# A change to a kernel

A Trainium2 kernel in raw Bass. Each change is traced through the code before it is run; then its result is given, and at the end why.

## The inputs

From the reference program:

~~~python
kernel_name = 'mk_macaron_d1_jaxref_r4_9a4957'
~~~

The reference program's inputs, by name, type and shape:

~~~text
L0_attn_x: float32 [4, 1024, 256]
L0_attn_ln_w: float32 [256]
L0_attn_ln_b: float32 [256]
L0_attn_W_in: float32 [256, 1120]
L0_attn_conv_w: float32 [4, 1, 544]
L0_attn_conv_b: float32 [544]
L0_attn_A_log: float32 [64]
L0_attn_Dp: float32 [64]
L0_attn_dt_bias: float32 [64]
L0_attn_rms_w: float32 [512]
L0_attn_W_out: float32 [512, 256]
L0_ffn_router_w: float32 [8, 256]
L0_ffn_w1: float32 [8, 256, 512]
L0_ffn_w2: float32 [8, 512, 256]
~~~

## The kernel

This version passes the check below. Parts that the changes do not touch are left out, as marked.

~~~python
import math
from contextlib import ExitStack
import concourse.bass as bass
from concourse import mybir
F32, F16, U8 = mybir.dt.float32, mybir.dt.float16, mybir.dt.uint8
U32, I32 = mybir.dt.uint32, mybir.dt.int32
ALU = mybir.AluOpType
ACT = mybir.ActivationFunctionType
AX = mybir.AxisListType
ds = bass.ds
P = 128
B, T, D = 4, 1024, 256
E, HID = 8, 512
QT = P // B
NT = B * T // P
KD, KH = D // P, HID // P
HT = NT // 2
CAP = HT * P + P
TILES = (2 * HT * P + E * (P - 1)) // P
# ... lines 20 to 25 left out
DI, DS_, DC, NH = 512, 16, 4, 64
HP = DI // NH
# ... lines 28 to 32 left out
XIN, YB, HB = 8, 3, 3
ROW = 2 * D + 6
SPARE = TILES - 2 * HT
NTAKE = 4
NTAKES = -(-TILES // NTAKE)
# ... lines 38 to 49 left out
C_W = [P, P, QT, E, E, NS, NS, 2 * (NT + 1), 2 * TILES]
# ... lines 51 to 54 left out
def uses(ring, place):
    return len(range(place, TILES, ring))
def before_tile(ring, t):
    return t - ring if t >= ring else max(range(t % ring, TILES, ring))
# ... lines 59 to 66 left out
def build(nc, a, out):
    with ExitStack() as ctx:
# ... lines 69 to 93 left out
        ychosen = nc.dram_tensor("ychosen", (2 * NT * P + 2 * P * 2 * TILES, D), F32, kind="Internal").ap()
# ... lines 95 to 148 left out
        ysb = [carve(D) for p in range(YB)]
# ... lines 150 to 158 left out
        bd = carve(NH * B * HP)
# ... lines 160 to 208 left out
        def S(name):
            if name not in s:
                s[name] = sem(name)
            return s[name]
# ... lines 213 to 265 left out
        def route_dve(dve, r, chain):
# ... lines 267 to 275 left out
            def stats(g):
# ... lines 277 to 288 left out
            def norm(g):
# ... lines 290 to 383 left out
            stats(0)
            stats(1)
            yield ("stats", 1)
            if r:
                dve.wait_ge(S("m_intra"), NT)
            norm(0)
            low(0)
            for g in range(NG):
                if g + 2 < HG + 2:
                    stats(g + 2)
                    yield ("stats", g + 2)
                if g + 1 < NG:
                    norm(g + 1)
                    yield ("norm", g + 1)
# ... lines 398 to 411 left out
                if g == HG - 1:
                    for late in range(HG + 2, NG):
                        stats(late)
# ... lines 415 to 512 left out
                    m = pe.matmul(to[:, GT_ * E:(GT_ + 1) * E], ones16, row(o, j, E), start=j == 0, stop=j == GT_ - 1)
                m.then_inc(S("rank_ps"), 1)
            turned_rows(0)
            logits(0)
            for g in range(NG):
                ranks(g)
                yield ("ranks", g)
                if g == 0 and r:
                    pe.wait_ge(S("m_GT"), NT)
                    pe.wait_ge(S("m_x"), NT)
                if g + 1 < NG:
                    turned_rows(g + 1)
                    yield ("turned", g + 1)
                    logits(g + 1)
                    yield ("logits", g + 1)
        def route_pool(pool, r):
            g0 = r * NG
            if r == 0:
                pool.memset(mhalf[:, :], -0.5).then_inc(S("mhalf_set"), 1)
                pool.wait_ge(S("mhalf_set"), 1)
            def power_of(g):
                pool.wait_ge(S("var"), g0 + g + 1)
                hold(pool, "pool")
                pool.tensor_tensor(row(rstd, g, GT_), row(var, g, GT_), row(mhalf, g, GT_), ALU.pow).then_inc(S("rstd"), 1)
            def spare(p):
                hold(pool, "pool")
                for i in range(SPARE):
                    pool.dma_start(disp[p][E * CAP + i * P:E * CAP + (i + 1) * P, :], zrow[:, :]).then_inc(S(f"spare{p}"), 16)
            power_of(0)
            power_of(1)
            yield ("power", 1)
            if r == 0:
                pool.memset(zrow[:, :], 0.0).then_inc(S("zrow_set"), 1)
                pool.wait_ge(S("zrow_set"), 1)
                pool.wait_ge(S("const_in"), 48)
                hold(pool, "pool")
                pool.tensor_copy(tail(zrow)[:, 0:2], const(C_TOK)[:, 2 * NT:]).then_inc(S("zrow_set"), 1)
                pool.wait_ge(S("zrow_set"), 2)
                spare(0)
            for g in range(NG):
                if g + 2 < HG + 2:
                    power_of(g + 2)
                    yield ("power", g + 2)
                if g == HG:
                    for late in range(HG + 2, NG):
                        power_of(late)
                    if r == 0:
                        spare(1)
                    yield ("power", NG - 1)
                pool.wait_ge(S("slot"), g0 + g + 1)
                pool.wait_ge(S("lo"), 2 * g0 + pair(g, 1) + 1)
                pool.wait_ge(S("tok"), g0 + g + 1)
                hold(pool, "pool")
                for i in range(2 * GT_):
                    j = i // 2
                    pool.indirect_dma_start(disp[g // HG], bass.IndirectOffsetOnAxis(ap=sloti[g % HG][:, i:i + 1], axis=0),
                                            drow[g % HG][:, j * ROW:(j + 1) * ROW], None).then_inc(S(f"scat_{g % HG}"), 16)
                    yield ("sent", g, i)
        def pads(eng, q, experts):
            eng.wait_ge(S("zrow_set"), 2)
            eng.wait_ge(S("pad"), q + 1)
            for e in experts:
                at = eng.value_load(padi[q % 2][0:1, e:e + 1], min_val=0, max_val=(E - 1) * CAP + HT * P)
                eng.dma_start(disp[q % 2][ds(at, P), :], zrow[:, :]).then_inc(S("padded"), 16)
        LATE = 18
        def first_row(eng, words, q, t):
            if t % THREE == 0 or not words:
                words[0] = eng.value_load(tabi[q % 2][0:1, t // THREE:t // THREE + 1], min_val=0, max_val=UNITS ** THREE - 1)
            unit = words[0] >> (UNITS.bit_length() - 1) * (t % THREE)
            if t % THREE < THREE - 1:
                unit = unit & (UNITS - 1)
            reg = eng.alloc_register(f"row_{eng.engine.name}_{q}_{t}")
            eng.reg_add(reg, eng.to_reg(eng.snap(unit * P)), 0)
            return eng.snap(reg, donate=True, min_val=0, max_val=E * CAP + (SPARE - 1) * P)
        def pool_tail(q, t):
            return q % 2 == 1 and t >= XIN
        def rows_in(q, t):
            return sum(16 if pool_tail(j // TILES, j % TILES) else 32 for j in range(q * TILES + t + 1)
                       if j % TILES % XIN == t % XIN)
        def tails_in(q, t):
# ... lines 593 to 599 stand in the diff
                p, t = s // TILES, s % TILES
                q, n = 2 * r + p, 2 * r * TILES + s
                if t == 0:
                    if p == 0:
                        pads(sp, q, range(0, E, 2))
                    sp.wait_ge(S("table"), q + 1)
                at = first_row(sp, words, q, t)
                if t == 0:
                    sp.wait_ge(S("padded"), 16 * E * (q + 1))
                    sp.wait_ge(S(f"spare{p}"), 16 * SPARE)
                    for j in range(HG):
                        sp.wait_ge(S(f"scat_{j}"), 16 * 2 * GT_ * (q + 1))
                    if n == 0:
                        sp.wait_ge(S("stage_used"), XTH_FREE)
                if p or t >= XIN:
                    late, was = (q, t - XIN) if t >= XIN else (q - 1, before_tile(XIN, t))
                    sp.wait_ge(S("up"), late * TILES + was + 1)
                    sp.wait_ge(S("didx"), late * NTAKES + was // NTAKE + 1)
                i = t % XIN
                sp.dma_start(xTh[i].rearrange("p (c t) -> p c t", t=P), disp[p][ds(at, P), 0:2 * D], transpose=True)\
                    .then_inc(S(f"xin_{i}"), 16)
                if not pool_tail(q, t):
                    sp.dma_start(xtail[i], disp[p][ds(at, P), 2 * D:ROW]).then_inc(S(f"xin_{i}"), 16)
                if s in SP_TURNS and r == 0:
                    until(turns, SP_TURNS[s])
                if r and p and LATE <= t < LATE + HT:
                    if t == LATE:
# ... lines 627 to 633 stand in the diff
            for s in range(2 * TILES):
                q, t, n = 2 * r + s // TILES, s % TILES, 2 * r * TILES + s
                if t + XIN < TILES and pool_tail(q, t + XIN):
                    if t == 0:
                        pool.wait_ge(S("table"), q + 1)
                        pool.wait_ge(S("padded"), 16 * E * (q + 1))
                        for j in range(HG):
                            pool.wait_ge(S(f"scat_{j}"), 16 * 2 * GT_ * (q + 1))
                    at = first_row(pool, words, q, t + XIN)
                    pool.wait_ge(S("didx"), q * NTAKES + t // NTAKE + 1)
                    hold(pool, "pool")
                    pool.dma_start(xtail[t % XIN], disp[q % 2][ds(at, P), 2 * D:ROW])\
                        .then_inc(S(f"tail_in{t // NTAKE % 2}"), 16)
                pool.wait_ge(S("didx"), q * NTAKES + t // NTAKE + 1)
                pool.wait_ge(S("ysb"), n + 1)
                hold(pool, "pool")
                pool.indirect_dma_start(ychosen, bass.IndirectOffsetOnAxis(ap=didx[:, t % NIDX:t % NIDX + 1], axis=0),
                                        ysb[n % YB][:, :], None).then_inc(S(f"yst_{n % YB}"), 16)
                if s in POOL_AT:
                    until(routing, POOL_AT[s])
                if s in POOL_TURNS and r == 0:
# ... lines 655 to 661 stand in the diff
            base = {}
            def expert(s):
                p, t = s // TILES, s % TILES
                if t == 0:
                    pe.wait_ge(S("table"), 2 * r + p + 1)
                    pe.wait_ge(S("stage_used"), 2 * NCHUNK)
                if t % PACK == 0:
                    w = t // PACK
                    words[p, w] = pe.value_load(octi[p][0:1, w:w + 1], min_val=0, max_val=E ** PACK - 1)
                e = (words[p, t // PACK] >> (3 * (t % PACK))) & (E - 1)
                base[s] = pe.to_reg(pe.snap(e * STEP, min_val=0, max_val=(E - 1) * STEP))
            def places(s, offsets, at):
                regs = [pe.alloc_register(f"w_{r}_{s}_{at}_{o}") for o in offsets]
                for reg, o in zip(regs, offsets):
                    pe.reg_add(reg, base[s], at + o)
                return {o: pe.snap(reg, donate=True, min_val=at + o, max_val=at + o + (E - 1) * STEP,
                                   guaranteed_mod_val=0, out_of_modulus=2) - at for reg, o in zip(regs, offsets)}
            def chunk(where, o, n):
                return weights[:, ds(where[o], 2 * n)].bitcast(F16)
            def up(s):
                q, t, n = 2 * r + s // TILES, s % TILES, 2 * r * TILES + s
                pe.wait_ge(S(f"xin_{t % XIN}"), rows_in(q, t))
                if n >= 2:
                    pe.wait_ge(S("hr"), n - 1)
                x = xTh[t % XIN]
                where = places(s, [2 * (i * WN + c * HID + m * P) for m in range(KH) for c in range(KD) for i in range(2)],
                               AT + 2 * (P - 1))
                for m in range(KH):
                    o = up_ps(n)[:, m * P:(m + 1) * P]
                    for c in range(KD):
                        hi, lo = x[:, c * P:(c + 1) * P], x[:, (KD + c) * P:(KD + c + 1) * P]
                        for n_, (w, v) in enumerate((("h", hi), ("h", lo), ("l", hi))):
                            mm = pe.matmul(o, chunk(where, 2 * ("hl".index(w) * WN + c * HID + m * P), P), v,
                                           start=c == 0 and n_ == 0, stop=c == KD - 1 and n_ == 2)
                mm.then_inc(S("up"), 1)
            def down(s):
                n = 2 * r * TILES + s
                pe.wait_ge(S("hl"), n + 1)
                if n >= 2:
                    pe.wait_ge(S("ysb"), n - 1)
                where = places(s, [2 * ((2 + i) * WN + c * D) for c in range(KH) for i in range(2)], AT)
                for c in range(KH):
                    hi, lo = hh[n % HB][:, c * P:(c + 1) * P], hl[n % HB][:, c * P:(c + 1) * P]
                    for n_, (x, w) in enumerate(((hi, "h"), (hi, "l"), (lo, "h"))):
                        mm = pe.matmul(down_ps(n), x, chunk(where, 2 * ((2 + "hl".index(w)) * WN + c * D), D),
                                       start=c == 0 and n_ == 0, stop=c == KH - 1 and n_ == 2)
                mm.then_inc(S("down"), 1)
            for s in range(2 * TILES + 3):
                if s < 2 * TILES:
                    expert(s)
                if 1 <= s <= 2 * TILES:
                    up(s - 1)
                if s >= 3:
                    down(s - 3)
                if s - 1 in PE_AT:
                    until(routing, PE_AT[s - 1])
                if s - 1 in PE_TURNS and r == 0:
                    until(turns, PE_TURNS[s - 1])
        def up_ps(n):
            return banks[6 + n % 2]
        def down_ps(n):
            return banks[4 + n % 2][:, 0:D]
# ... lines 724 to 731 stand in the diff
            pads(act, 2 * r, range(1, E, 2))
            def relu(s):
                n = 2 * r * TILES + s
                if n == 0:
                    act.wait_ge(S("stage_used"), 4 * NCHUNK)
                act.wait_ge(S("up"), n + 1)
                if n >= 2:
                    act.wait_ge(S("hq"), n - 1)
                act.activation(hr[n % 2][:, :], up_ps(n)[:, :], ACT.Relu, scale=1.0 / WSCALE).then_inc(S("hr"), 1)
                act.wait_ge(S("hr"), n + 1)
                if n >= HB:
                    act.wait_ge(S("down"), n - HB + 1)
                act.activation(hh[n % HB][:, :], hr[n % 2][:, :], ACT.Square).then_inc(S("hh"), 1)
            def yout(s):
                n = 2 * r * TILES + s
                act.wait_ge(S("down"), n + 1)
                if n >= YB:
                    act.wait_ge(S(f"yst_{n % YB}"), 16 * (n // YB))
                act.activation(ysb[n % YB][:, :], down_ps(n), ACT.Copy).then_inc(S("ysb"), 1)
            for s in range(2 * TILES + 2):
                if s < 2 * TILES:
                    relu(s)
                if s >= 2:
                    yout(s - 2)
                if s in ACT_AT:
                    until(routing, ACT_AT[s])
                if s in ACT_TURNS and r == 0:
                    until(turns, ACT_TURNS[s])
                if PADS_AT <= s < PADS_AT + E:
                    pads(act, 2 * r + 1, [s - PADS_AT])
                late = s - TILES - LATE - 5
                if r and 0 <= late < HT and late % 4 == 0:
                    store_rows(act, late // 4)
# ... lines 765 to 771 stand in the diff
                if pool_tail(q, t0):
                    dve.wait_ge(S(f"tail_in{t0 // NTAKE % 2}"), tails_in(q, t0))
                for t in range(t0, t0 + w):
                    if not pool_tail(q, t):
                        dve.wait_ge(S(f"xin_{t % XIN}"), rows_in(q, t))
                    if q or t >= NIDX:
                        n = (q, t - NIDX) if t >= NIDX else (q - 1, before_tile(NIDX, t))
                        n = n[0] * TILES + n[1]
                        dve.wait_ge(S(f"yst_{n % YB}"), 16 * (n // YB + 1))
                b = q * NTAKES + t0 // NTAKE
                x = tails.rearrange("p (s c) -> p s c", c=3)[:, t0 % XIN:t0 % XIN + w]
                pl = place[b % 2]
                other, at, pad = pl[:, 0:w], pl[:, NTAKE:NTAKE + w], pl[:, 2 * NTAKE:2 * NTAKE + w]
                s = q % 2 * TILES + t0
                chain.link(dve.tensor_tensor(other, x[:, :, 2], tabf[q % 2][:, t0:t0 + w], ALU.not_equal))
                chain.link(dve.tensor_tensor(at, x[:, :, 0], other, ALU.add))
                chain.link(dve.tensor_tensor(pad, x[:, :, 1], const(C_PAD)[:, s:s + w], ALU.mult))
                dve.tensor_tensor(didx[:, t0 % NIDX:t0 % NIDX + w], at, pad, ALU.add).then_inc(S("didx"), 1)
            def low(n):
                dve.wait_ge(S("hr"), n + 1)
                if n >= 2:
                    dve.wait_ge(S("hl"), n - 1)
                dve.tensor_tensor(hq[n % 2][:, :], hr[n % 2][:, :], hr[n % 2][:, :], ALU.mult).then_inc(S("hq"), 1)
                dve.wait_ge(S("hq"), n + 1)
                dve.wait_ge(S("hh"), n + 1)
                if n >= HB:
                    dve.wait_ge(S("down"), n - HB + 1)
                dve.tensor_tensor(hl[n % HB][:, :], hq[n % 2][:, :], hh[n % HB][:, :], ALU.subtract).then_inc(S("hl"), 1)
            until(routing, ("split",))
            for s in range(2 * TILES):
                q, t = 2 * r + s // TILES, s % TILES
                low(2 * r * TILES + s)
                if t % NTAKE == 1:
                    take(q, t - 1)
                if s in DVE_AT:
                    until(routing, DVE_AT[s])
                if s in DVE_TURNS and r == 0:
                    until(turns, DVE_TURNS[s])
                if r and TILES + LATE - 2 <= s < TILES + LATE - 2 + HT:
                    combine(dve, s - (TILES + LATE - 2))
        def chosen(k):
            return ychosen[ds(k * (2 * P), 2 * P), :].rearrange("(p j) d -> p (j d)", j=2)
        def all_stored(eng, q):
            for p in range(YB):
                eng.wait_ge(S(f"yst_{p}"), 16 * len(range(p, (q + 1) * TILES, YB)))
        def combine_load(sp, k):
            if k >= NYL:
                sp.wait_ge(S("yl_used"), k - NYL + 1)
            sp.dma_start(yl[k % NYL], chosen(k)).then_inc(S(f"yl_{k % NYL}"), 16)
        def combine_sync(sp):
            all_stored(sp, 3)
            for k in range(HT, NT):
                combine_load(sp, k)
        def combine(dve, k):
            y = yl[k % NYL]
            dve.wait_ge(S(f"yl_{k % NYL}"), 16 * (k // NYL + 1))
            dve.scalar_tensor_tensor(out=Xk(k), in0=y[:, 0:D], scalar=row(wts, 2 * k, 1), in1=Xk(k),
                                     op0=ALU.mult, op1=ALU.add).then_inc(S("xhalf"), 1)
            dve.wait_ge(S("xhalf"), k + 1)
            dve.scalar_tensor_tensor(out=Xk(k), in0=y[:, D:2 * D], scalar=row(wts, 2 * k + 1, 1), in1=Xk(k),
                                     op0=ALU.mult, op1=ALU.add).then_inc(S("yl_used"), 1)
        def combine_dve(dve):
            for k in range(HT, NT):
                combine(dve, k)
        def store_rows(act, g):
            n = NT // 8
            act.wait_ge(S("yl_used"), n * (g + 1))
            for b in range(B):
                act.dma_start(out[b].rearrange("(k t) d -> t k d", t=QT)[:, g * n:(g + 1) * n, :],
                              X[b * QT:(b + 1) * QT, g * n * D:(g + 1) * n * D].rearrange("t (k d) -> t k d", d=D))\
                    .then_inc(S("stored"), 16)
        def store_out(act):
            for g in range(4, 8):
                store_rows(act, g)
            act.wait_ge(S("stored"), 16 * B * 8)
        def vc(i, j=0, n=None):
            return vec[:, V_OFF[i] + j:V_OFF[i] + j + (n or V_W[i])]
        def heads(ap, n):
            return ap.unsqueeze(2).to_broadcast([ap.shape[0], NH, n])
        def by_head(ap):
# ... lines 852 to 866 left out
        FIRST, OVER, LAST = -5, -1, NT + 1
# ... lines 868 to 872 left out
        def mamba_dve(dve, routing, chain):
# ... lines 874 to 892 left out
            yield ("setup",)
# ... lines 894 to 896 left out
            def stats(k):
# ... lines 898 to 903 left out
            def norm(k):
# ... lines 905 to 910 left out
            def steps(k):
# ... lines 912 to 924 left out
            def conv(k):
# ... lines 926 to 928 left out
                for c in range(DC - 1):
# ... lines 930 to 935 left out
                    yield ("conv", k, c)
# ... lines 937 to 986 left out
                    .then_inc(S("m_M"), 1)
            def gate(k):
                p = k % 2
                dve.wait_ge(S("m_sum"), 16 * (k + 1))
                dve.wait_ge(S("m_gz"), k + 1)
                dve.tensor_tensor(G[:, :], yi[p][:, :], gz[p][:, :], ALU.mult).then_inc(S("m_G"), 1)
            for i in range(FIRST, LAST):
                if inside(i):
                    weighted(i)
                    carried(i)
                    faded(i)
                if inside(i + 2):
                    stats(i + 2)
                    yield ("stats", i + 2)
                if inside(i):
                    decays(i, 0)
                if inside(i - 1):
                    gate(i - 1)
                if inside(i):
                    decays(i, 1)
                if inside(i + 2):
                    norm(i + 2)
                    yield ("norm", i + 2)
                if inside(i):
                    decays(i, 2)
                    decays(i, 3)
                if inside(i + 1):
                    yield from conv(i + 1)
                if i == NT - 1:
                    until(routing, ("stats", 1))
                if inside(i):
                    gate_in(i)
                if inside(i + 1):
                    silu(i + 1)
                    masked(i + 1)
                    own_batch(i + 1)
                    yield ("masked", i + 1)
                if inside(i + 2):
                    steps(i + 2)
                    yield ("steps", i + 2)
                if inside(i + 1):
                    pairs(i + 1)
                    stepped(i + 1)
                if i == NT - 1:
                    until(routing, ("place", 0))
        def mamba_pool(pool, routing):
            pool.wait_ge(S("m_in"), 16 * 6)
            pool.memset(taps(1, QT, DC - 1), 0.0).then_inc(S("m_zeroed"), 1)
            def deviation(k):
                pool.wait_ge(S("m_va"), k + 1)
                hold(pool, "pool")
                pool.tensor_tensor(ma[:, 10:12], ma[:, 8:10], mhalf[:, 0:2], ALU.pow).then_inc(S("m_ra"), 1)
            def rms(k):
                pool.wait_ge(S("m_ss"), k + 1)
                hold(pool, "pool")
                pool.tensor_scalar(mss[:, 1:2], mss[:, 0:1], 1.0 / DI, 4.0 * EPS, ALU.mult, ALU.add)\
                    .then_inc(S("m_ms"), 1)
                pool.wait_ge(S("m_ms"), k + 1)
                after(pool, "m_x", k)
                hold(pool, "pool")
                pool.tensor_tensor(mss[:, 2:3], mss[:, 1:2], mhalf[:, 0:1], ALU.pow).then_inc(S("m_rr"), 1)
            def add_out(k):
                pool.wait_ge(S("m_x"), k + 1)
                pool.wait_ge(S("m_xm"), k + 1)
                pool.dma_start(Xk(k), xo[k % 2][:, :], accum_op=ALU.add).then_inc(S("m_xout"), 16)
            def add_carried(k):
                pool.wait_ge(S("m_yd"), k + 1)
                pool.wait_ge(S("m_yi"), k + 1)
                pool.dma_start(yi[k % 2][:, :], yc[:, :], accum_op=ALU.add).then_inc(S("m_car"), 16)
            def add_state(k):
                pool.wait_ge(S("m_hn"), k + 1)
                pool.wait_ge(S("m_Hd"), k + 1)
                pool.dma_start(Hs[:, :], hn[:, :], accum_op=ALU.add).then_inc(S("m_state"), 16)
            def add_turned(k):
                p = k % 2
                pool.wait_ge(S("m_yw"), 64 * (k + 1))
                pool.wait_ge(S("m_car"), 16 * (k + 1))
                pool.dma_start(yi[p][:, :], turned_y[p * P:(p + 1) * P, :], accum_op=ALU.add).then_inc(S("m_sum"), 16)
            def add_choice(k, j):
                pool.wait_ge(S("m_yg"), 2 * k + j + 1)
# ... lines 1067 to 1075 stand in the diff
                    add_choice(i + 3, 0)
                    yield ("choice", i + 3, 0)
                if inside(i + 2):
                    deviation(i + 2)
                    yield ("deviation", i + 2)
                if inside(i):
                    add_state(i)
                if inside(i - 1):
                    rms(i - 1)
# ... lines 1085 to 1090 stand in the diff
                    add_turned(i)
                if i == NT:
                    until(routing, ("sent", 0, 2 * GT_ - 1))
                if inside(i - 1):
                    add_out(i - 1)
        def mamba_sync(sp):
            def load(k):
                after(sp, "m_xsum", 32 * (k - 1))
                sp.dma_start(yg[k % 2][:, :], chosen(k)).then_inc(S(f"yg_{k % 2}"), 16)
            def spread(k):
                if k == 0:
                    sp.wait_ge(S("m_zeroed"), 2)
                sp.wait_ge(S("m_dtx"), k + 1)
                after(sp, "m_intra", k)
                for b in range(B):
                    sp.dma_start(bd[b * QT:(b + 1) * QT, b * DI:(b + 1) * DI], dtx[k % 2][b * QT:(b + 1) * QT, :])\
                        .then_inc(S("m_bd"), 16)
            def move(k):
                p = k % 2
                whole = turned_y[p * P:(p + 1) * P, :]
                after(sp, "m_sum", 16 * (k - 1))
                sp.wait_ge(S("m_y1"), k + 1)
                for j in range(4):
                    sp.dma_start(whole.rearrange("(b t) (j c) -> j t b c", b=B, j=4)[j],
                                 y1[j * QT:(j + 1) * QT, :].rearrange("t (b c) -> t b c", b=B)).then_inc(S("m_yw"), 16)
            sp.wait_ge(S("stage_used"), 4 * NCHUNK)
            sp.dma_start(upto[:, :], a["upto"]).then_inc(S("m_upto"), 16)
            all_stored(sp, 0)
            for i in range(FIRST, LAST):
                if i == OVER:
                    all_stored(sp, 1)
                if inside(i):
                    move(i)
                if inside(i + 5):
                    load(i + 5)
                    yield ("load", i + 5)
                if inside(i + 1):
                    spread(i + 1)
        def mamba_act(act, routing):
            act.wait_ge(S("m_in"), 16 * 6)
            act.wait_ge(S("m_alog"), 2)
            act.activation(negA[:, :], negA[:, :], ACT.Exp).then_inc(S("m_expA"), 1)
            act.wait_ge(S("table"), 2)
            for j in range(HG):
                act.wait_ge(S(f"scat_{j}"), 16 * 2 * GT_ * 2)
            yield ("setup",)
            def choices(k):
                p = k % 2
                act.wait_ge(S(f"yg_{p}"), 16 * (k // 2 + 1))
                for j in range(2):
                    act.activation(yg[p][:, j * D:(j + 1) * D], yg[p][:, j * D:(j + 1) * D], ACT.Identity,
                                   scale=row(wts, 2 * k + j, 1)).then_inc(S("m_yg"), 1)
            def sums(k):
                act.wait_ge(S("m_ep"), k + 1)
                after(act, "m_Hd", k)
                act.activation(ee[:, :], sums_ps, ACT.Exp, scale=1.0 / ASCALE).then_inc(S("m_ee"), 1)
            def decays(k, g):
                act.wait_ge(S("m_Lp"), 4 * k + g + 1)
                if g == 0:
                    after(act, "m_intra", k)
                act.activation(by_heads(g), banks[5 - g % 2][:, :].rearrange("p (t h) -> p h t", h=NH), ACT.Exp, scale=1.0 / ASCALE)\
                    .then_inc(S("m_L"), 1)
            def squares(k):
                act.wait_ge(S("m_G"), k + 1)
                act.activation(tz[:, :], G[:, :], ACT.Square, accum_out=mss[:, 0:1]).then_inc(S("m_ss"), 1)
            def turned_gate(k):
                act.wait_ge(S("m_GTp"), k + 1)
                after(act, "m_o", k)
                act.activation(GT[:, :], banks[1][:, :], ACT.Copy).then_inc(S("m_GT"), 1)
            def gate_in(k):
                act.wait_ge(S("m_z"), k + 1)
                after(act, "m_ss", k)
                after(act, "m_gz", k)
                act.activation(tz[:, :], banks[3][:, :], ACT.Tanh, scale=0.5).then_inc(S("m_tz"), 1)
            def shifted(k):
                act.wait_ge(S("m_shift"), 2 * (k + 1))
                act.activation(Xk(k), Xk(k), ACT.Identity, scale=ma[:, 12:13], bias=ma[:, 13:14]).then_inc(S("m_xm"), 1)
            def normed(k):
                act.wait_ge(S("m_xT"), k + 1)
                after(act, "m_z", k - 1)
# ... lines 1171 to 1185 left out
            def steps(k):
# ... lines 1187 to 1192 left out
            def factors(k):
# ... lines 1194 to 1197 left out
            def last_taps(k):
                p = k % 2
                act.wait_ge(S("m_U"), k) if k else act.wait_ge(S("m_zeroed"), 1)
# ... lines 1201 to 1211 left out
            def channels(k):
# ... lines 1213 to 1243 left out
            for i in range(FIRST, LAST):
# ... lines 1245 to 1248 left out
                if inside(i + 4):
                    choices(i + 4)
                    yield ("choices", i + 4)
# ... lines 1252 to 1258 left out
                if inside(i + 1):
                    sums(i + 1)
                    yield ("sums", i + 1)
                if inside(i):
                    gate_in(i)
                if inside(i + 2):
                    shifted(i + 2)
                    yield ("shifted", i + 2)
                    normed(i + 2)
                    last_taps(i + 2)
                    yield ("normed", i + 2)
# ... lines 1270 to 1273 left out
                if inside(i + 1):
                    tanh_conv(i + 1)
                    yield ("tanh", i + 1)
                if inside(i + 2):
                    steps(i + 2)
                    channels_bc(i + 2)
                    factors(i + 2)
                    yield ("factors", i + 2)
# ... lines 1282 to 1284 left out
                if inside(i + 2):
                    channels(i + 2)
                    yield ("channels", i + 2)
# ... lines 1288 to 1291 left out
        def mamba_pe(pe, routing):
# ... lines 1293 to 1302 left out
            def sums(k):
# ... lines 1304 to 1322 left out
                    rows = slice(r * B * DS_, (r + 1) * B * DS_)
                    m = pe.matmul(across[:, r * DI // 2:(r + 1) * DI // 2], cm[k % 2][rows, :], Hs[rows, :], start=True, stop=True)
                m.then_inc(S("m_inter"), 1)
            def decays(k, g):
                p = k % 2
                if g == 0:
                    after(pe, "m_x", k - 1)
                elif g == 1:
                    pe.wait_ge(S("m_dtx"), k + 1)
                else:
                    pe.wait_ge(S("m_L"), 4 * k + g - 1)
                for t in range(g * TG, (g + 1) * TG):
                    o = banks[5 - g % 2][:, (t - g * TG) * NH:(t - g * TG + 1) * NH]
                    for n in range(2):
                        m = pe.matmul(o, upto[:, t * P:(t + 1) * P], a16[p][:, n * NH:(n + 1) * NH], start=n == 0, stop=n == 1)
                m.then_inc(S("m_Lp"), 1)
            def state(k):
                pe.wait_ge(S("m_yi"), k + 1)
                pe.wait_ge(S("m_dtxw"), k + 1)
                pe.wait_ge(S("m_bt"), k + 1)
                for r in range(2):
                    m = pe.matmul(banks[7][r * B * DS_:(r + 1) * B * DS_, 0:DI // 2], bt[k % 2][:, :],
                                  dtxw[:, r * DI // 2:(r + 1) * DI // 2], start=True, stop=True)
                m.then_inc(S("m_sp"), 1)
            def gate_in(k):
                pe.wait_ge(S("m_yd"), k + 1)
                proj(banks[3][:, :], wz, DI, 0, k % 2, True).then_inc(S("m_z"), 1)
            def turned_gate(k):
                pe.wait_ge(S("m_G"), k + 1)
                if inside(k + 2):
                    pe.wait_ge(S("m_U"), k + 3)
                for j in range(NB):
                    m = pe.transpose(banks[1][:, j * P:(j + 1) * P], G[:, j * P:(j + 1) * P], ident)
                m.then_inc(S("m_GTp"), 1)
            def project_out(k):
                pe.wait_ge(S("m_GT"), k + 1)
                if inside(k + 1):
                    pe.wait_ge(S("m_L"), 4 * (k + 1) + 3)
                for j in range(NB):
                    m = pe.matmul(banks[5][:, 0:D], GT[:, j * P:(j + 1) * P], wo[:, j * D:(j + 1) * D],
                                  start=j == 0, stop=j == NB - 1)
                m.then_inc(S("m_o"), 1)
            def turned_norm(k):
                pe.wait_ge(S("m_xn"), k + 1)
                after(pe, "m_ee", k)
                for c in range(KD):
                    m = pe.transpose(banks[0][:, c * P:(c + 1) * P], xn[:, c * P:(c + 1) * P], ident)
                m.then_inc(S("m_xT"), 1)
            def project_steps(k):
                pe.wait_ge(S("m_xnT"), k + 1)
                after(pe, "m_v", k)
                proj(v_ps, wdt, NH, 0, k % 2, True, last=False)
                for n in range(3):
                    m = pe.matmul(v_ps, one[:, :], bias[:, n * NH:(n + 1) * NH], start=False, stop=n == 2)
                m.then_inc(S("m_dtp"), 1)
            def project_bc(k):
                pe.wait_ge(S("m_xnT"), k + 1)
                after(pe, "m_Ub", k)
                after(pe, "m_cb", k - 1)
                after(pe, "m_bt", k - 1)
                proj(banks[2][:, 0:P], wbc, P, 0, k % 2, False).then_inc(S("m_bcp"), 1)
            def project_in(k):
                pe.wait_ge(S("m_xnT"), k + 1)
                after(pe, "m_U", k)
                after(pe, "m_GT", k - 2)
                for j in range(NB):
                    m = proj(banks[1][:, j * P:(j + 1) * P], wx, DI, j * P, k % 2, False)
                m.then_inc(S("m_up"), 1)
            def intra(k):
                pe.wait_ge(S("m_bd"), 16 * B * (k + 1))
                after(pe, "m_y1", k)
                pe.wait_ge(S("m_yi"), k + 1)
                pe.wait_ge(S("m_M"), 4 * (k + 1))
                by_t = R[:, :].rearrange("p (h t) -> p h t", t=QT)
                by_b = bd[:, :].rearrange("p (b h e) -> p h b e", b=B, e=HP)
                for r in range(NH // 4):
                    for j in range(4):
                        h = j * (NH // 4) + r
                        m = pe.matmul(banks[6][j * QT:(j + 1) * QT, r * B * HP:(r + 1) * B * HP], by_t[:, h], by_b[:, h],
                                      start=True, stop=True)
                m.then_inc(S("m_intra"), 1)
            def turned_channels(k):
                pe.wait_ge(S("m_si"), k + 1)
                after(pe, "m_L", 4 * k)
                for j in range(NB):
                    m = pe.transpose(banks[4][:, j * P:(j + 1) * P], th[:, j * P:(j + 1) * P], ident)
                m.then_inc(S("m_xsp"), 1)
            def pairs(k):
                n = B * DS_
                pe.wait_ge(S("m_g"), 2 * (k + 1))
                after(pe, "m_cb", k)
                after(pe, "m_bt", k)
                if inside(k + 1):
                    pe.wait_ge(S("m_Ub"), k + 2)
                pe.wait_ge(S("m_cmc"), k + 1)
                pe.matmul(cb_ps, bm[:, :], cmc[k % 2][:, :], start=True, stop=True)
                pe.transpose(bt_ps, bm[:, :], ident[0:n, 0:n]).then_inc(S("m_cbp"), 1)
            def skipped(k):
                after(pe, "m_gz", k)
                for j in range(NB):
                    m = pe.matmul(banks[3][:, j * P:(j + 1) * P], th[:, j * P:(j + 1) * P], diagD[:, j * P:(j + 1) * P],
                                  start=True, stop=True)
                m.then_inc(S("m_xdp"), 1)
            pe.wait_ge(S("m_upto"), 16)
            for i in range(FIRST, LAST):
                if inside(i):
                    inter(i)
                    decays(i, 0)
                    decays(i, 1)
                    state(i)
                    decays(i, 2)
                    decays(i, 3)
                    gate_in(i)
                if inside(i - 1):
                    turned_gate(i - 1)
                if inside(i + 1):
                    sums(i + 1)
                    yield ("sums", i + 1)
                if inside(i - 1):
                    project_out(i - 1)
                if inside(i + 2):
                    turned_norm(i + 2)
                    yield ("turned_norm", i + 2)
                if inside(i):
                    intra(i)
                if inside(i + 2):
                    project_steps(i + 2)
                    project_bc(i + 2)
                    project_in(i + 2)
                    yield ("projected", i + 2)
                if inside(i + 1):
                    turned_channels(i + 1)
                    pairs(i + 1)
                    skipped(i + 1)
                if i == NT - 1:
                    until(routing, ("ranks", 0))
        block = ctx.enter_context(nc.Block())
        @block.sync
        def _(sp):
            sync_load(sp)
            mamba_load(sp)
            turns = mamba_sync(sp)
            experts_sync(sp, 0, turns)
            until(turns, None)
            experts_sync(sp, 1)
            combine_sync(sp)
        @block.scalar
        def _(act):
            routing = route_act(act, 0)
            later = route_act(act, 1)
            turns = mamba_act(act, later)
            experts_act(act, 0, routing, turns)
            until(turns, None)
            experts_act(act, 1, later)
            store_out(act)
        @block.gpsimd
        def _(pool):
            routing = route_pool(pool, 0)
            later = route_pool(pool, 1)
            turns = mamba_pool(pool, later)
            experts_store(pool, 0, routing, turns)
            until(turns, None)
            experts_store(pool, 1, later)
        @block.vector
        def _(dve):
            chain = Chain(dve, S("chain"))
# ... lines 1489 to 1503 left out
def constants():
# ... lines 1505 to 1508 left out
    parts = {
# ... lines 1510 to 1518 left out
        C_PAD: np.broadcast_to(2 * P * np.arange(2 * TILES)[None, :], (P, 2 * TILES)),
# ... lines 1520 to 1527 left out
def kernel(**inputs):
# ... lines 1529 to 1534 left out
    channels = np.concatenate([np.arange(DI), DI + np.arange(2 * DS_).reshape(2, 1, DS_).repeat(B, 1).ravel()])
    cw = g["attn_conv_w"][:, 0, channels].reshape(DC, NB + 1, P).transpose(2, 1, 0).reshape(P, -1)
    cbias = g["attn_conv_b"][channels].reshape(NB + 1, P).T
# ... lines 1538 to 1556 left out
~~~

## The check

Each version is built for the chip and then run in the instruction-level simulator with its race detector on. The run must end, and the outputs must be finite and agree with the reference within bounds. A version can fail by a data race, a semaphore race, a deadlock, NaN or inf, wrong values, a read of memory that it has not written, or a refusal by the build. The simulator fills memory that was never written with NaN and refuses most reads of bytes that still belong to an earlier tile.

## Change 1, to the kernel above

~~~diff
--- before.py
+++ after.py
@@ -593,7 +593,7 @@
             b = t // NTAKE
             return sum(16 for j in range(q * TILES + min(NTAKE * b + NTAKE, TILES))
                        if pool_tail(j // TILES, j % TILES) and j % TILES // NTAKE % 2 == b % 2)
-        SP_TURNS = {52: ("load", 0), 53: ("load", 1), 63: ("load", 2)}
+        SP_TURNS = {50: ("load", 0), 51: ("load", 1), 58: ("load", 2), 62: ("load", 3)}
         def experts_sync(sp, r, turns=()):
             words = {}
             for s in range(2 * TILES):
@@ -627,7 +627,8 @@
                         all_stored(sp, 2)
                     combine_load(sp, t - LATE)
         POOL_AT = {5 + i * 29 // 31: ("sent", HG + i // (2 * GT_), i % (2 * GT_)) for i in range(2 * GT_ * HG)}
-        POOL_TURNS = {54: ("choice", 0, 0), 56: ("choice", 0, 1), 58: ("choice", 1, 0), 60: ("deviation", 0), 62: ("choice", 1, 1)}
+        POOL_TURNS = {50: ("choice", 0, 0), 52: ("choice", 0, 1), 54: ("choice", 1, 0), 57: ("deviation", 0), 58: ("choice", 1, 1),
+                      62: ("choice", 2, 0), 68: ("deviation", 1), 71: ("choice", 2, 1)}
         def experts_store(pool, r, routing, turns=()):
             until(routing, ("power", NG - 1))
             words = {}
@@ -655,7 +656,7 @@
                     until(turns, POOL_TURNS[s])
         PE_AT = {3: ("ranks", 4), 4: ("turned", 5), 6: ("logits", 5), 9: ("ranks", 5), 10: ("turned", 6), 12: ("logits", 6),
                  15: ("ranks", 6), 16: ("turned", 7), 18: ("logits", 7), 21: ("ranks", 7)}
-        PE_TURNS = {64: ("turned_norm", 0), 67: ("projected", 0), 73: ("sums", 0)}
+        PE_TURNS = {60: ("turned_norm", 0), 63: ("projected", 0), 69: ("sums", 0), 73: ("turned_norm", 1), 76: ("projected", 1)}
         def experts_pe(pe, r, routing, turns=()):
             until(routing, ("logits", HG))
             words = {}
@@ -724,8 +725,8 @@
         ACT_AT = {1: ("rows", 5), 2: ("ratio", 4), 5: ("turned", 5), 7: ("rows", 6), 8: ("ratio", 5), 11: ("turned", 6),
                   13: ("rows", 7), 14: ("ratio", 6), 17: ("turned", 7), 20: ("ratio", 7)}
         PADS_AT = 25
-        ACT_TURNS = {46: ("setup",), 53: ("choices", 0), 55: ("choices", 1), 63: ("shifted", 0), 65: ("normed", 0), 68: ("factors", 0),
-                     69: ("channels", 0), 75: ("sums", 0)}
+        ACT_TURNS = {44: ("setup",), 50: ("choices", 0), 52: ("choices", 1), 59: ("shifted", 0), 61: ("normed", 0), 64: ("factors", 0),
+                     65: ("channels", 0), 70: ("sums", 0), 73: ("shifted", 1), 75: ("normed", 1), 77: ("tanh", 0)}
         def experts_act(act, r, routing, turns=()):
             until(routing, ("ratio", HG - 1))
             until(routing, ("turned", HG))
@@ -765,7 +766,8 @@
         DVE_AT = {0: ("norm", 5), 1: ("choose", 4), 2: ("low", 5), 4: ("place", 4), 6: ("norm", 6), 7: ("choose", 5),
                   8: ("low", 6), 10: ("place", 5), 12: ("norm", 7), 13: ("choose", 6), 14: ("low", 7), 16: ("place", 6),
                   19: ("choose", 7), 22: ("place", 7), 23: ("table", 1, 0), 24: ("table", 1, 1), 25: ("table", 1, 2), 26: None}
-        DVE_TURNS = {44: ("setup",), 59: ("stats", 0), 62: ("norm", 0), 70: ("steps", 0), 71: ("stats", 1)}
+        DVE_TURNS = {42: ("setup",), 55: ("stats", 0), 59: ("norm", 0), 66: ("steps", 0), 67: ("stats", 1), 71: ("norm", 1),
+                     72: ("conv", 0, 0), 73: ("conv", 0, 1), 74: ("conv", 0, 2)}
         def experts_dve(dve, r, routing, chain, turns=()):
             def take(q, t0):
                 w = min(NTAKE, TILES - t0)
@@ -1067,9 +1069,6 @@
                 after(pool, "m_xsum", 16 * (2 * k + j))
                 pool.dma_start(Xk(k), yg[k % 2][:, j * D:(j + 1) * D], accum_op=ALU.add).then_inc(S("m_xsum"), 16)
             for i in range(FIRST, LAST):
-                if i == OVER:
-                    all_stored(pool, 1)
-                    pool.memset(bd[:, :], 0.0).then_inc(S("m_zeroed"), 1)
                 if inside(i):
                     add_carried(i)
                 if inside(i + 3):
@@ -1085,6 +1084,9 @@
                 if inside(i + 3):
                     add_choice(i + 3, 1)
                     yield ("choice", i + 3, 1)
+                if i == OVER:
+                    all_stored(pool, 1)
+                    pool.memset(bd[:, :], 0.0).then_inc(S("m_zeroed"), 1)
                 if i == NT - 1:
                     until(routing, ("power", 1))
                 if inside(i):
~~~

### Trace

1. Hunks in order.
 - SP_TURNS: load(0..2) move to SP steps 50, 51, 58; load(3) is new at 62. Touches `yg`, `yg_0/1`, `m_xsum`.
 - POOL_TURNS: choices and deviation(0) move to 50..58; choice(2,0), deviation(1), choice(2,1) are new at 62, 68, 71. Touches `X`, `ma`, `m_xsum`, `m_ra`.
 - PE_TURNS: 60, 63, 69; turned_norm(1) at 73 and projected(1) at 76 are new. Touches banks 0 to 2 and `v_ps`.
 - ACT_TURNS: all earlier; shifted(1), normed(1), tanh(0) are new at 73, 75, 77.
 - DVE_TURNS: all earlier; norm(1) at 71 and conv(0,0..2) at 72..74 are new.
 - mamba_pool: the `OVER` block (`all_stored(pool, 1)`, memset of `bd`, `m_zeroed`) moves behind choice(i+3,1).

2. Constants. NT = 32, HT = 16, TILES = (4096+1016)//128 = 39, so r=0 runs s = 0..77 with n = s. ACT runs s = 0..79 with `yout(s - 2)`. PE runs s = 0..80 with `up(s - 1)`, `down(s - 3)`, and turns keyed by s-1.

3. Moved block: can Pool wait for its own unissued stores? `all_stored(pool, 1)` needs 26 stores on each `yst_p`, all 78. At i=-1 the generator now yields choice(2,0), deviation(1), choice(2,1) and only then meets the block. The last turn, `71: ("choice", 2, 1)`, stops at that yield. The block runs at `until(turns, None)`, after store 77. At the old place the turn at 62 would have run into it, so the move is needed. `spread(0)` still waits `m_zeroed` 2, and `load(4)` waits m_xsum 96, which choice(2,1) supplies before the memset. This closes.

4. SP loads: does SP stall the experts for ever? load(0) and load(1) need `stage_used` 32, for which relu(0) has already waited, and `all_stored(sp, 0)`, stores 0..38. load(2) at 58 waits m_xsum 32, from Pool 50 and 52. Pool 52 needs yout(52) at ACT 54, hence up(54) and xin 54, issued already. load(3) at 62 waits m_xsum 64, from choice(1,1) at Pool 58. That needs yout(58) at ACT 60, PE loop 61 and xin 60, already issued. On the way ACT 59 runs choices(2), needing load(2) at SP 58, and shifted(0), needing norm(0) at DVE 59, which presumably needs deviation(0) at Pool 57. Pool 57 needs yout(57), issued in ACT 59 before its turn. No cycle.

5. Tails. DVE `take(1, 20)` at s=60 needs tails through t=23, sent by Pool at t=15, s=54. `take(1, 36)` at s=76 needs t=38, sent by Pool at s=69, after deviation(1) at 68. Deviation(1) waits `m_va` 2, from stats(1) at DVE 67, which follows choice(1,1) at 58. This closes.

6. New middle-stage turns. norm(1) at DVE 71 follows Pool 68, which needs ACT 70's yout(68), before that step's sums(0). sums(0) at ACT 70 passes choices(3), fed by load(3) at SP 62, and waits `m_ep` from PE loop 70. turned_norm(1) at PE loop 74 waits `m_xn` 2 (DVE 71) and `m_ee` 1 (ACT 70). normed(1) at ACT 75 follows `m_xT` 2. projected(1) at PE loop 77 waits `m_xnT` 2 and `m_U` 1. No cycle in the printed waits. The bodies of conv, tanh_conv and ACT lines 1270 to 1273 are left out.

7. Early setup. DVE setup at 42 and ACT setup at 44: low(42) needs up(42), which needs xin 42, issued after SP passed the `scat_j` waits at s=39. Routing scatters have landed by then.

8. Banks in the new PE turns: projected(1) ends with `banks[1]`, `banks[2]` and `v_ps`; up uses 6 and 7, down uses 4 and 5. Where `v_ps` lies is left out, but projected(0) already wrote it among the experts. PE stops at ("projected", 1) before turned_channels(0).

9. What the early tanh(0) releases. ACT s=77 issues relu(77), yout(75), then tanh(0). yout(76) and yout(77) come at s=78 and 79, behind tanh(0). Before the change tanh(0) ran only at `until(turns, None)`, behind yout(77). Which writer relied on that order? PE's next act after down(77) at loop 80 is turned_channels(0):
 `pe.wait_ge(S("m_si"), k + 1)`, `after(pe, "m_L", 4 * k)`, then transposes into `banks[4][:, j * P:(j + 1) * P]`.
 For k=0 the second asks for a count of 0, so only `m_si` ≥ 1 binds.

10. Who last uses bank 4 in the experts? `down_ps(n)` is `banks[4 + n % 2]`, so down(76) writes bank 4 and yout(76) reads it on ACT. PE's waits on ACT's evacuation are `pe.wait_ge(S("ysb"), n - 1)`: down(77) asks ysb ≥ 76, that is yout(75). down(76) asks 75. No printed PE wait asks for ysb ≥ 77 before turned_channels(0).

11. Does `m_si` still imply yout(76)? silu(0) stands in the DVE loop directly behind conv(0), and its body is left out; with tanh_conv feeding it, the old chain was yout(77), tanh(0), silu(0), `m_si`, transposes. DVE resumes right after conv(0,2) once low(77) is done. Its expert waits are `hr`, `hh`, `hq`, `hl`, `down`, `tail_in` and older `yst` counts; the last take (s=76) waits for tails that Pool sent by s=69 and looks back to reused didx slots, not to store 76. With tanh(0) ahead of yout(76), the chain carries yout(75) only. Nothing printed orders ACT's read of bank 4 in yout(76) before PE's transposes into bank 4.

12. Could another wait catch it? pairs(0) waits `m_Ub` ≥ 2, and channels_bc(1) on ACT follows yout(77), but pairs comes after turned_channels on PE. The same wait protects bank 5 in decays(0,0), which come still later. Banks 6 and 7 are covered, since relu(77) precedes tanh(0) on ACT. Only bank 4 is open. In time, yout(76) starts when down(76) ends, and PE still has down(77) to do, so the values may come out right; the ordering is missing all the same. The Trainium skill's PSUM page states that a TensorE write and a ScalarE access to one bank and quadrant must be kept apart by a semaphore, as the hardware does not arbitrate.

13. Weighing. Deadlock closes on the printed waits, the moved memset included. The fault met is the unordered pair on bank 4: yout(76) on ACT against turned_channels(0) on PE, which the early tanh(0) released. It rests on `m_si` coming from the DVE silu with no further ACT wait, a left-out body. The forecast is a data race on a PSUM bank.

Verdict before the run: it fails with a data race (chance of passing: 27 in 100).

### Result

The version failed with a data race.

~~~text
PsumBankConflict: PSUM bank conflict (core 0): PE WRITE(bank4) and the earlier Activation READ(bank4) both use PSUM bank 4, partitions 0-31, and nothing orders them: the earlier instruction is Activation instruction #359 and engine PE is only synchronized with Activation instructions through #358.
Prior Instruction I-4767 : ACT Activation wait:S[yst_1]>=400 out=[dt.float32@arena_set+5912:[[8984, 128], [1, 256]]] in=[dt.float32@bank4_set:[[512, 128], [1, 256]], 0, 1, 0] func=ActivationFunctionType.Copy  update:S[ysb]++1
Current Instruction I-24125 :  PE Matmult wait:S[m_si]>=1 out=[dt.float32@bank4_set:[[512, 128], [1, 128]]] in=[dt.float32@cst_set:[[544, 128], [1, 128]], dt.float32@lake_set+2680:[[8952, 128], [1, 128]]] start_tensor_calc=True stop_tensor_calc=True is_transpose=True tile_size=(128, 128) tile_position=(0, 0) 
~~~

## Trying a fix

Steps 9 to 11 found it: Activation #359, whose `yst_1` count of 400 marks `yout(76)`, follows the tanh(0) turn at 77, so `m_si` orders PE only through #358. The repair can put that bank 4 read before the release; moving the turn to 78 does.

~~~diff
--- before.py
+++ after.py
@@ -727,5 +727,5 @@
         PADS_AT = 25
         ACT_TURNS = {44: ("setup",), 50: ("choices", 0), 52: ("choices", 1), 59: ("shifted", 0), 61: ("normed", 0), 64: ("factors", 0),
-                     65: ("channels", 0), 70: ("sums", 0), 73: ("shifted", 1), 75: ("normed", 1), 77: ("tanh", 0)}
+                     65: ("channels", 0), 70: ("sums", 0), 73: ("shifted", 1), 75: ("normed", 1), 78: ("tanh", 0)}
         def experts_act(act, r, routing, turns=()):
             until(routing, ("ratio", HG - 1))
~~~

At s=78 `yout(76)` is issued before the turn, so `m_si` should now carry the bank 4 read to PE; `down(77)` uses bank 5. No cycle appears, since `yout(76)` needs only `down(76)` and an older store. Bank 5 still rests on `m_Ub` reaching 2 after `yout(77)`, likely in left-out lines. The moved Pool block may hide another lost order, because norm(1) no longer follows all the stores. Passing is more likely than not. Chance of passing: 74 in 100.

The patched version passed the check.

The simulator's race detector reported no unordered access in the patched version, which was not run on a chip. The patch cures the fault by order, giving up one ACT step of tanh(0)'s early start. `yout(77)` still follows that turn, so the order on bank 5 rests on left-out bodies, and that `m_Ub` carries it is a guess. That norm(1) formerly followed all stores is likewise a guess at its left-out body. The check calls for no other mend.

## Why change 1 failed

The rule is in the message and on the Trainium skill's PSUM page: a TensorE write and a ScalarE read of one bank and quadrant need a semaphore, as the hardware does not arbitrate. In the first kernel the last ACT turn was `75: ("sums", 0)`, so tanh(0) ran at `until(turns, None)`, behind every evacuation of the first expert pass. A chip could raise a collision or give the read wrong data (not run).

The trace in hindsight. Steps 9 to 11 decided it, and they hold.

Step 12 is false in "yout(76) starts when down(76) ends": it also stands behind tanh(0) and waits for 25 stores on `yst_1`, the last of tile 73. The read can thus start later than `down(76)` ends.

Step 11 rested on the left-out silu and tanh_conv bodies. The message, and the pass after only the tanh(0) turn moved, bear it out. Step 12's claim on `m_Ub` rested on the left-out channels_bc body; the pass shows bank 5 ordered in the simulator, not by which wait. Step 6 rested on left-out bodies for `m_ep` and `m_xn`; the patched version, which keeps every other turn, settles in the simulator that no deadlock follows, as it does for steps 3 to 5.

To carry over. When a turn on one engine moves ahead of that engine's last evacuations of a PSUM bank, check whether the semaphore chain which the bank's next writer waits on still passes behind those evacuations, or names their count itself.
